# A change to a kernel

A Trainium2 kernel in raw Bass. Each change is traced through the code before it is run; then its result is given, and at the end why.

## The inputs

From the reference program:

~~~python
kernel_name = 'mk_decoder_preln_d2_seqx_r8_137bc7'
~~~

The reference program's inputs, by name, type and shape:

~~~text
x: float32 [2, 256, 128]
ctx_768: float32 [2, 512, 96]
L0_attn_mask: bool [256, 256]
L0_attn_Wq: float32 [128, 128]
L0_attn_Wk: float32 [128, 128]
L0_attn_Wv: float32 [128, 128]
L0_attn_Wout: float32 [128, 128]
L0_xattn_Wq: float32 [128, 512]
L0_xattn_Wk: float32 [96, 512]
L0_xattn_Wv: float32 [96, 512]
L0_xattn_Wout: float32 [512, 128]
L0_xattn_bout: float32 [128]
L0_ffn_g_info: float32 [12, 2, 128]
L0_ffn_W_qkv: float32 [128, 384]
L0_ffn_W_proj: float32 [128, 128]
L0_ffn_b_proj: float32 [128]
L1_attn_Wq: float32 [128, 128]
L1_attn_Wk: float32 [128, 128]
L1_attn_Wv: float32 [128, 128]
L1_attn_Wbeta: float32 [128, 16]
L1_attn_Wg: float32 [128, 128]
L1_attn_Wout: float32 [128, 128]
L1_attn_ln_g: float32 [128]
L1_attn_ln_b: float32 [128]
L1_xattn_Wq: float32 [128, 1024]
L1_xattn_Wk: float32 [96, 1024]
L1_xattn_Wv: float32 [96, 1024]
L1_xattn_Wo: float32 [1024, 128]
L1_xattn_bo: float32 [128]
L1_ffn_W_fc: float32 [512, 128]
L1_ffn_ln_w: float32 [512]
L1_ffn_ln_b: float32 [512]
L1_ffn_W_proj: float32 [128, 512]
~~~

## The kernel

This version passes the check below. Parts that the changes do not touch are left out, as marked.

~~~python
from contextlib import ExitStack
import numpy as np
import concourse.bass as bass
from concourse import mybir
ALU = mybir.AluOpType
ACT = mybir.ActivationFunctionType
AX = mybir.AxisListType.X
F32 = mybir.dt.float32
F16 = mybir.dt.float16
P = 128
B = 2
S = 256
T = B * S
NT = T // P
D = 128
SC = 512
DC = 96
NC_T = B * SC // P
REG = 5
H16 = 16
LN_EPS = 1e-5
LN_EXP = "natural_log_exp_and_others"
BIG = 32768.0
C_ID, C_MASK = 0, 128
M_NQ, M_NK, M_BIASK, M_BLK = 0, 1, 2, 3
NCF = C_MASK + 8
R_SEL, R_POS, R_NEG = 0, 8 * 128, 9 * 128
NCH = 10 * 128
# ... lines 29 to 45 left out
class Phase:
    def __init__(self, name, heads, dh, first_unit, first_slot, wide):
        self.name, self.heads, self.dh = name, heads, dh
        self.small = dh == 8
        self.hu = 4 if self.small else 2
        self.U = heads // self.hu
        self.scale = dh ** -0.5
        self.unit0, self.chunk0 = first_unit, first_slot
        self.ahead = [(wide.name, "k", u, i) for u in range(3) for i in range(2)] if wide else []
        self.before, self.after = [], []
        self.order = []
        self.slots = []
        self.plan(wide)
    def values(self, a, b):
        return [(self.name, "v", 0, i) for i in range(a, b)]
    def plan(self, wide):
        U = self.U
# ... lines 63 to 103 left out
INPUTS = {
# ... lines 105 to 113 left out
def decoder(nc, g, cf, ch, out):
# ... lines 115 to 117 left out
    A0 = Phase("attn0", 16, 8, 0, 0, X0)
    phases = [A0, X0, F0, Y1]
    by_name = {ph.name: ph for ph in phases}
    X0.before = X0.values(0, 5)
    F0.before, F0.after, Y1.before = Y1.values(3, 7), Y1.values(7, 11), Y1.values(11, 13)
    aux_index = {job: i for i, job in enumerate(
        job for ph in phases for job in ph.before + ph.order + ph.after)}
    def freed(*job):
        return f"aux_free{aux_index[job] % 3}", aux_index[job] // 3 + 1
    with ExitStack() as ctx:
        def sb(name, shape, dt=F32):
            return ctx.enter_context(nc.sbuf_tensor(name, shape, dt))
        sems = {}
        def sem(name):
            if name not in sems:
                sems[name] = ctx.enter_context(nc.semaphore(name))
            return sems[name]
        cst = sb("cst", [P, NCF])
        csth = sb("csth", [P, NCH], F16)
        ident = cst[:, C_ID:C_ID + P]
        def col(i):
            return cst[:, C_MASK + i:C_MASK + i + 1]
# ... lines 140 to 148 left out
        ctxT = sb("ctxT", [DC, NC_T * P])
        wa = {n: sb("wa_" + n, [P, D]) for n in ("q", "k", "v")}
        wqkv = sb("wqkv", [P, 3 * D])
        WR = {(f, n): sb(f"wr_{f}_{n}", [P, 4 * P]) for f in ("attn0", "mixer") for n in "qk"}
# ... lines 153 to 157 left out
        wo2 = {"cross0": sb("wo_c0", [P, 4, D]), "cross1": sb("wo_c1", [P, 8, D])}
# ... lines 159 to 171 left out
        V = sb("V", [P, NC_T, 1024])
# ... lines 173 to 178 left out
        zn = sb("zn", [P, 8, T])
# ... lines 180 to 192 left out
        NR = 4 * B * REG
# ... lines 194 to 211 left out
        def room(i):
            if i < 8:
                return zn[:, i, :]
            if i < 12:
                return V8[:, i - 8, :, :].rearrange("p h c -> p (h c)")
            return Pr[:, (i - 12) // 2, (i - 12) % 2 * 512:(i - 12) % 2 * 512 + 512]
        Preg = zn[0:4 * REG, 0:4, :].rearrange("p u (b s) -> p (u b) s", b=B)
        ctx_tok = Pr[:, 0, 0:NC_T * DC].rearrange("p (a c) -> p a c", c=DC)
        PS = ctx.enter_context(nc.psum_tensor("PS", [P, 6, 512], F32))
        SC3 = PS[:, 0:3, :]
        AUX = PS[:, 3:6, :]
        SCR, WORK = PS[:, 0:4, :], PS[:, 4:6, :]
        ACC = ctx.enter_context(nc.psum_tensor("ACC", [P, 2, 512], F32))
# ... lines 225 to 227 left out
        for ph in phases:
# ... lines 229 to 238 left out
        for ph in phases:
# ... lines 240 to 244 left out
        def turn_tiles(part):
            return range(NT) if part == 2 else range(2 * part, 2 * part + 2)
        def d_half(i, part):
            return room(10).bitcast(F16)[:, part * T:(part + 1) * T] if i == 0 else hi[:, part, :]
        def h_half(t, part):
            return room(8 + t % 2).bitcast(F16)[:, part * 512:(part + 1) * 512]
        def split_h(dve, v, t):
            dve.wait_ge(sem("hT_high"), t + 1)
            v.tensor_tensor(h_half(t, 1), WORK[:, t % 2, :], h_half(t, 0), ALU.subtract).then_inc(sem("hT_split"), 1)
        den_count = {(ph.name, a): ph.chunk0 // 2 + a + 1 for ph in phases for a in range(2 * ph.U)}
        z_count = {(ph.name, a): k * 8 + a + 1 for k, ph in enumerate((A0, F0)) for a in range(8)}
        def wait_free(engine, *job):
            name, count = freed(*job)
            engine.wait_ge(sem(name), count)
        block = ctx.enter_context(nc.Block())
        @block.sync
        def _(sp):
            def load(dst, src, name, n=1):
                sp.dma_start(dst, src).then_inc(sem(name), 16)
            def bcast(v):
                return v.unsqueeze(0).to_broadcast([P, v.shape[0]])
# ... lines 266 to 287 left out
            def rows(ph, u, part):
                wait_free(sp, ph.name, "turn", u, part)
                name, _ = row_waits[ph.name, u, part]
                cols = slice(turn_tiles(part)[0] * P, (turn_tiles(part)[-1] + 1) * P)
                for j in range(ph.hu):
                    dst = Qr[32 * j + 24:32 * j + 25, u % 3, j, cols] if ph.small else \
                        Q2[64 - 64 * j:65 - 64 * j, u % 3, j, cols]
                    sp.dma_start(dst, mrow[j:j + 1, (ph.unit0 + u) % 2, cols]).then_inc(sem(name), 16)
# ... lines 296 to 312 left out
            for ph in phases:
                if ph is F0:
                    sp.wait_ge(sem("x_done"), 2)
                    load(wfc[:], g["f_Wfc"].rearrange("(a p) d -> p a d", p=P), "wf_in")
                    load(wpj[:], g["f_Wpj"], "wf_in")
                    load(lnw1[:], bcast(g["f_lnw"]), "wf_in")
                    load(lnb1[:], bcast(g["f_lnb"]), "wf_in")
                for name, kind, u, i in ph.order:
                    if kind == "turn":
                        rows(ph, u, i)
                    elif not by_name[name].small and (kind, i) in (("k", 1), ("q", 0)):
                        place(by_name[name], kind, u)
            sp.wait_ge(sem("y_done"), 1)
# ... lines 326 to 328 left out
        def _(pool):
            done = {}
            def alone(ins, name):
                done[name] = done.get(name, 0) + 1
                ins.then_inc(sem(name), 1)
                pool.wait_ge(sem(name), done[name])
# ... lines 335 to 343 left out
            def delta_sums():
                by_tok = lambda r: r.rearrange("p (t d) -> p t d", t=NT)
                pool.wait_ge(sem("wd_in"), 16 * 8)
                pool.wait_ge(sem("d_gate"), 1)
                pool.wait_ge(sem("d_turned"), 4)
                for i, w in enumerate((lng, lnb)):
                    nc.gpsimd.tensor_tensor(by_tok(room(4 + i)), by_tok(room(3)), w[:].unsqueeze(1).to_broadcast([P, NT, D]),
                                            ALU.mult).then_inc(sem("gates_set"), 1)
                for j in range(1, 8):
                    pool.wait_ge(sem("d_prod"), j + 1)
                    before = room(12) if j == 1 else room(0)
                    alone(nc.gpsimd.tensor_tensor(room(0), before, room(12 + j % 2), ALU.add), "d_sum")
            for ph in phases:
                if ph is Y1:
                    delta_sums()
                for c in range(0 if ph.small else 4 * ph.U):
                    n = ph.chunk0 + c
                    a = n // 2
                    if a >= 2 and n % 2 == 0:
                        pool.wait_ge(sem("den_ready"), a - 1)
                    pool.wait_ge(sem("exp_done"), 2 * n + 2)
                    p = Pr[:, n % 3, :].rearrange("p (k hq) -> p k hq", k=2)
                    t = Psum[:, a % 2, :]
# ... lines 367 to 371 left out
            for t in range(NT):
                pool.wait_ge(sem("h_scaled"), t + 1)
                h = room(2 * t + 1)
                nc.gpsimd.tensor_tensor(h, h, lnb1[:], ALU.add).then_inc(sem("h_norm"), 1)
        @block.tensor
        def _(pe):
            mm = nc.tensor.matmul
            def norm_transpose(n, jobs=()):
                for job in jobs:
                    aux(job)
                pe.wait_ge(sem("xn_done"), n + 1)
                for t in range(NT):
                    last = nc.tensor.transpose(SCR[:, 1, t * P:(t + 1) * P], xn[:, t, :], ident)
                last.then_inc(sem("xnT_ready"), 1)
                pe.wait_ge(sem("xnT_done"), n + 1)
                for job in jobs[-3:]:
                    wait_free(pe, *job)
            def aux(job):
                name, kind, u, i = job
                ph = by_name[name]
                n = aux_index[job]
                dst = AUX[:, n % 3, :]
                if n >= 3:
                    pe.wait_ge(sem(f"aux_free{n % 3}"), n // 3)
                if kind in "kq" and ph.small:
                    classes = ph.name == "mixer"
                    last = mm(dst, WR[ph.name, kind][:, u * P:(u + 1) * P], xnT[:], start=True, stop=not classes)
                    if classes:
                        if u == 0 and kind == "k":
                            pe.wait_ge(sem("cls_done"), 1)
                        rows = cls_k if kind == "k" else cls_q
                        for c, r in enumerate((R_POS, R_NEG)):
                            last = mm(dst, csth[0:1, r:r + P], rows[0:1, c, :, :].rearrange("p b s -> p (b s)"),
                                      start=False, stop=(c == 1))
                elif kind == "k":
                    last = mm(dst, wk2[ph.name][:, u * P:(u + 1) * P], ctxT[:, i * SC:(i + 1) * SC], start=True, stop=True)
                elif kind == "q":
                    last = mm(dst, wq2[ph.name][:, u * P:(u + 1) * P], xnT[:], start=True, stop=True)
                elif kind == "v":
                    t, half = divmod(i, ph.heads // 8)
                    last = mm(dst, ctxT[:, t * P:(t + 1) * P], wv2[ph.name][:, half * 512:(half + 1) * 512],
                              start=True, stop=True)
                elif kind == "max":
                    if i == 0:
                        prepared(ph, u)
                    t, b = i // 2, i // 4
                    if ph.small:
                        for e in range(2):
                            j = 2 * (i % 2) + e
                            last = mm(dst[:, e * S:(e + 1) * S], Qr[:, u % 3, j, t * P:(t + 1) * P],
                                      Kr[:, u, b * S:(b + 1) * S], start=True, stop=True)
                    else:
                        last = mm(dst, Q1[:, u % 3, i % 2, t * P:(t + 1) * P],
                                  K1[:, u % 3, i % 2, b * SC:(b + 1) * SC], start=True, stop=True)
                elif kind == "tg":
                    pe.wait_ge(sem("abs_sums"), 2)
                    last = mm(dst[:, 0:2], ones[:], gam[:, 0:2], start=True, stop=True)
                elif kind == "tt":
                    pe.wait_ge(sem("ternary"), i + 1)
                    w = wpj[:] if i else wfc[:].rearrange("p a b -> p (a b)")
                    for a in range(4):
                        last = nc.tensor.transpose(dst[:, a * P:(a + 1) * P], w[:, a * P:(a + 1) * P], ident)
                elif kind == "rs":
                    wait_free(pe, name, "k", u, 0)
                    pe.wait_ge(sem("qx_done"), 1)
                    for b in range(B):
                        last = mm(dst[0:4 * REG, b * S:(b + 1) * S], Qx[:, b, u, :, :].rearrange("p j r -> p (j r)"),
                                  Kr[:, u, b * S:(b + 1) * S], start=True, stop=True)
                elif kind == "rt":
                    pe.wait_ge(sem("reg_exp"), 4)
                    for ub in range(8):
                        for k in range(2):
                            c = (ub * 2 + k) * 4 * REG
                            last = nc.tensor.transpose(dst[:, c:c + 4 * REG], Preg[:, ub, k * P:(k + 1) * P],
                                                       ident[0:4 * REG, 0:4 * REG])
                elif kind == "rv":
                    wait_free(pe, name, "rt", 0, 0)
                    for b in range(B):
                        for k in range(2):
                            for j in range(4):
                                last = mm(dst[32 * j:32 * j + 32, b * REG:(b + 1) * REG], V8[:, 2 * b + k, 4 * u + j, :],
                                          PregT[:, (u * B + b) * 2 + k, j * REG:(j + 1) * REG],
                                          start=(k == 0), stop=(k == 1), tile_position=(0, 32 * j))
                elif kind == "rz":
                    for w in (2 * i, 2 * i + 1):
                        wait_free(pe, name, "rv", w, 0)
                    for ub in range(4 * i, 4 * i + 4):
                        last = nc.tensor.transpose(dst[0:REG, (ub % 4) * P:(ub % 4 + 1) * P],
                                                   Zreg[:, ub * REG:(ub + 1) * REG], ident)
                else:
                    end = 8 if i == 2 else 4 * i + 4
                    for last_max in range(end - 3, end):
                        wait_free(pe, name, "max", u, last_max)
                    for t in turn_tiles(i):
                        last = nc.tensor.transpose(dst[0:ph.hu, t * P:(t + 1) * P],
                                                   mx[:, u % 2, t, 0:ph.hu], ident)
                last.then_inc(sem("aux_ready"), 1)
            def prepared(ph, u):
                if ph.small:
                    wait_free(pe, ph.name, "k", u, 0)
                    wait_free(pe, ph.name, "q", u, 0)
                else:
                    for kind in "kq":
                        name, count = place_count[ph.name, kind, u]
                        pe.wait_ge(sem(name), count)
                    wait_free(pe, ph.name, "q", u, 0)
            def scores(ph, s, half):
                u, c = divmod(s, 4)
                b, k = c // 2, c % 2
                n = ph.chunk0 + s
                m = 2 * n + half
                if m >= 3:
                    pe.wait_ge(sem("exp_done"), m - 2)
                if half == 0 and (c == 0 or (c == 2 and u == 0)):
                    name, count = row_waits[ph.name, u, 2 if u else b]
                    pe.wait_ge(sem(name), count)
                if half == 0 and c == 0:
                    prepared(ph, u)
                dst = SC3[:, m % 3, :]
                if ph.small:
                    last = mm(dst, Kr[:, u, b * S + k * P:b * S + (k + 1) * P],
                              Qr[:, u % 3, 2 * half:2 * half + 2, b * S:(b + 1) * S], start=True, stop=True)
                else:
                    keys = slice(b * SC + (2 * k + half) * P, b * SC + (2 * k + half + 1) * P)
                    for h in range(2):
                        for first, (K_, Q_) in enumerate(((K1, Q1), (K2, Q2))):
                            last = mm(dst[:, h * S:(h + 1) * S], K_[:, u % 3, h, keys],
                                      Q_[:, u % 3, h, b * S:(b + 1) * S], start=(first == 0), stop=(first == 1))
                last.then_inc(sem("scores_ready"), 1)
            def values(ph, s, half):
                u, c = divmod(s, 4)
                b, k = c // 2, c % 2
                n = ph.chunk0 + s
                a = n // 2
                pe.wait_ge(sem("exp_done"), 2 * n + 1 + half)
                if half == 0:
                    if k == 0 and a >= 2:
                        pe.wait_ge(sem("norm_done"), a - 1)
                    if s == 0 and not ph.small:
                        for i in range(3):
                            wait_free(pe, ph.name, "v", 0, NC_T * ph.heads // 8 - 3 + i)
                if ph.small:
                    if half == 0:
                        return
                    if s == 0:
                        pe.wait_ge(sem("v8_done"), 1 if ph is A0 else 2)
                    for j in range(4):
                        last = mm(ACC[32 * j:32 * j + 32, a % 2, 0:S], V8[:, 2 * b + k, 4 * u + j, :],
                                  Pr[:, n % 3, j * S:(j + 1) * S], start=(k == 0), stop=(k == 1),
                                  tile_position=(0, 32 * j))
                else:
                    kk = half
                    kt = 2 * k + kk
                    for h in range(2):
                        last = mm(ACC[64 * h:64 * h + 64, a % 2, 0:S],
                                  V[:, b * 4 + kt, (2 * u + h) * 64:(2 * u + h + 1) * 64],
                                  Pr[:, n % 3, (2 * kk + h) * S:(2 * kk + h + 1) * S],
                                  start=(kt == 0), stop=(kt == 3), tile_position=(0, 64 * h))
                if half == 1:
                    last.then_inc(sem("values_done"), 1)
            def select(ph, a):
                n = ph.chunk0 // 2 + a
                if ph.small:
                    pe.wait_ge(sem("z_copied"), z_count[ph.name, a])
                    for t in range(2):
                        last = nc.tensor.transpose(ACC[:, n % 2, S + t * P:S + (t + 1) * P],
                                                   Zs[:, n % 2, t * P:(t + 1) * P], ident)
                else:
                    pe.wait_ge(sem("sums_done"), sum_count[2 * n + 1])
                    for h in range(2):
                        last = mm(ACC[64 * h:64 * h + 64, n % 2, S:2 * S], ones[:, 0:64],
                                  Psum[:, n % 2, h * S:(h + 1) * S], start=True, stop=True,
                                  tile_position=(0, 64 * h))
                last.then_inc(sem("den_ready"), 1)
            def run_units(ph):
                for job in ph.head:
                    aux(job)
                for slot in ph.slots:
                    jobs = list(slot["aux"])
                    parts = []
                    if slot["main"] is not None:
                        parts += [(scores, slot["main"], 0), (scores, slot["main"], 1)]
                    if slot["pv"] is not None:
                        parts += [(values, slot["pv"], 0), (values, slot["pv"], 1)]
                    while parts or jobs:
                        if parts:
                            f, s, half = parts.pop(0)
                            f(ph, s, half)
                        if jobs:
                            aux(jobs.pop(0))
                    if slot["select"] is not None:
                        select(ph, slot["select"])
                for job in ph.order[-3:]:
                    wait_free(pe, *job)
            def project_out(ph, w):
                a = (ph.chunk0 + 4 * ph.U) // 2
                pe.wait_ge(sem("norm_done"), a)
                if ph.name == "mixer":
                    pe.wait_ge(sem("regs_merged"), 1)
                if ph.small:
                    for t in range(NT):
                        last = nc.tensor.transpose(SCR[:, 1, t * P:(t + 1) * P],
                                                   zt[:, t, :, :].rearrange("p h d -> p (h d)"), ident)
                    last.then_inc(sem("zT_ready"), 1)
                    pe.wait_ge(sem("zT_done"), 1 if ph.name == "attn0" else 2)
                    for t in range(NT):
                        last = mm(SCR[:, 0, t * P:(t + 1) * P], xnT[:, t * P:(t + 1) * P], w, start=True, stop=True)
                    last.then_inc(sem("out_ready"), 1)
                    return
                for t in range(NT):
                    for u in range(ph.U):
                        last = mm(SCR[:, 0, t * P:(t + 1) * P], zn[:, u, t * P:(t + 1) * P], w[:, u, :],
                                  start=(u == 0), stop=(u == ph.U - 1))
                last.then_inc(sem("out_ready"), 1)
            def values_small(w, n):
                for t in range(NT):
                    last = mm(SCR[:, 2, t * P:(t + 1) * P], xnT[:, t * P:(t + 1) * P], w, start=True, stop=True)
                last.then_inc(sem("v8_ready"), 1)
            pe.wait_ge(sem("cst_in"), 16)
            norm_transpose(0)
            pe.wait_ge(sem("ctx_in"), 16)
            for t in range(NC_T):
                last = nc.tensor.transpose(ACC[0:DC, t // 4, (t % 4) * P:(t % 4 + 1) * P], ctx_tok[:, t, :], ident)
            last.then_inc(sem("ctxT_ready"), 1)
            pe.wait_ge(sem("wa_in"), 48)
            pe.wait_ge(sem("ctxT_done"), 1)
            values_small(wa["v"][:], 0)
            pe.wait_ge(sem("wr_done"), 1)
            pe.wait_ge(sem("cross0_w_in"), 16 * 5)
            run_units(A0)
            pe.wait_ge(sem("wo8_in"), 32)
            project_out(A0, wo8["attn0"][:])
            norm_transpose(1, X0.before)
            pe.wait_ge(sem("ones_set"), 2)
            pe.wait_ge(sem("x_done"), 1)
            run_units(X0)
            project_out(X0, wo2["cross0"])
            pe.wait_ge(sem("cross1_w_in"), 16 * 5)
            norm_transpose(2, F0.before)
            pe.wait_ge(sem("wm_in"), 48)
            pe.wait_ge(sem("x_done"), 2)
            for t in range(NT):
                last = mm(SCR[:, 0, t * P:(t + 1) * P], xnT[:, t * P:(t + 1) * P], wqkv[:, 0:D], start=True, stop=True)
            last.then_inc(sem("qtok_ready"), 1)
            values_small(wqkv[:, 2 * D:3 * D], 1)
            pe.wait_ge(sem("sim_done"), 1)
            for t in range(NT):
                last = nc.tensor.transpose(ACC[0:1, 0, t * P:(t + 1) * P], sim[:, t:t + 1], ident)
            last.then_inc(sem("simrow_ready"), 1)
            pe.wait_ge(sem("wr_done"), 2)
            pe.wait_ge(sem("xreg_done"), 1)
            pe.wait_ge(sem("csth_in"), 16)
            qx_out = SCR[:, 1, 0:NR].rearrange("p (b u r) -> p b u r", b=B, u=4)
            for u in range(4):
                mm(qx_out[:, :, u, :], WR["mixer", "q"][:, u * P:(u + 1) * P], xreg[:], start=True, stop=False)
                last = mm(qx_out[:, :, u, :], csth[0:1, R_NEG:R_NEG + P], negx[:], start=False, stop=True)
            last.then_inc(sem("qx_ready"), 1)
            run_units(F0)
            project_out(F0, wo8["mixer"][:])
            norm_transpose(3, F0.after)
            pe.wait_ge(sem("wd_in"), 16 * 8)
            pe.wait_ge(sem("x_done"), 3)
            def by_token(dst, w, width):
                for t in range(NT):
                    last = mm(dst[:, t * width:(t + 1) * width], xnT[:, t * P:(t + 1) * P], w, start=True, stop=True)
                last.then_inc(sem("d_proj"), 1)
            by_token(SCR[:, 0, :], wd["k"][:], P)
            by_token(SCR[:, 1, :], wd["q"][:], P)
            by_token(SCR[:, 3, :], wbeta[:], H16)
            by_token(SCR[:, 2, :], wd["v"][:], P)
            by_token(ACC[:, 0, :], wd["g"][:], P)
            for i, (src, dst) in enumerate(((4, WORK[:, 0, :]), (5, WORK[:, 1, :]), (14, ACC[:, 1, :]), (15, SCR[:, 3, :]))):
                pe.wait_ge(sem("d_token"), i + 1)
                for t in range(NT):
                    last = nc.tensor.transpose(dst[:, t * P:(t + 1) * P], room(src)[:, t * P:(t + 1) * P], ident)
                last.then_inc(sem("d_turned"), 1)
            pe.wait_ge(sem("d_split"), 2)
            pe.wait_ge(sem("csth_in"), 16)
            def spread(i, j):
                if j >= 2:
                    pe.wait_ge(sem("d_kfree" if i == 0 else "d_prod"), j - 1)
                if i == 1 and j == 1:
                    pe.wait_ge(sem("d_terms"), 2)
                for part in range(2):
                    last = mm(SCR[:, 2 * i + j % 2, :], csth[:, R_SEL + j * P:R_SEL + (j + 1) * P],
                              d_half(i, part), start=(part == 0), stop=(part == 1))
                last.then_inc(sem("d_spread_k" if i == 0 else "d_spread_q"), 1)
# ... lines 659 to 662 left out
            for t in range(NT):
                last = nc.tensor.transpose(WORK[:, 1, t * P:(t + 1) * P], room(0)[:, t * P:(t + 1) * P], ident)
            last.then_inc(sem("d_o_ready"), 1)
            pe.wait_ge(sem("d_y"), 1)
            for t in range(NT):
                last = nc.tensor.transpose(ACC[:, 1, t * P:(t + 1) * P], room(1)[:, t * P:(t + 1) * P], ident)
            last.then_inc(sem("d_yT_ready"), 1)
            pe.wait_ge(sem("d_yT"), 1)
            for t in range(NT):
                last = mm(SCR[:, 0, t * P:(t + 1) * P], room(2)[:, t * P:(t + 1) * P], wd["o"][:], start=True, stop=True)
            last.then_inc(sem("out_ready"), 1)
            norm_transpose(4, Y1.before)
            pe.wait_ge(sem("x_done"), 4)
            run_units(Y1)
            project_out(Y1, wo2["cross1"])
            norm_transpose(5)
            pe.wait_ge(sem("x_split"), 1)
            for i in range(2):
                wait_free(pe, "cross1", "tt", 0, i)
            for t in range(NT):
                for part in range(2):
                    last = mm(SCR[:, t, :], hi[:, part, t * P:(t + 1) * P],
                              fcT[:].rearrange("p a b -> p (a b)"), start=(part == 0), stop=(part == 1))
                last.then_inc(sem("h_ready"), 1)
            def turn_hidden(t):
                pe.wait_ge(sem("h_norm"), t + 1)
                if t >= 2:
                    pe.wait_ge(sem("hT_split"), t - 1)
                for a in range(4):
                    last = nc.tensor.transpose(WORK[:, t % 2, a * P:(a + 1) * P],
                                               room(2 * t + 1)[:, a * P:(a + 1) * P], ident)
                last.then_inc(sem("hT_ready"), 1)
            turn_hidden(0)
            for t in range(NT):
# ... lines 697 to 699 left out
                for a in range(4):
                    for part in range(2):
                        last = mm(ACC[:, 1, t * P:(t + 1) * P], h_half(t, part)[:, a * P:(a + 1) * P],
                                  pjT[:, a, :], start=(a == 0 and part == 0), stop=(a == 3 and part == 1))
                last.then_inc(sem("h_out" if t < NT - 1 else "out_ready"), 1)
        @block.scalar
        def _(act):
            A = nc.scalar.activation
            wide_sums = [0]
            def inv_root(n, jobs=()):
                for job in jobs[:1]:
                    aux(job)
                act.wait_ge(sem("var_done"), n + 1)
                A(rt1[:], rt2[:], ACT.Ln).then_inc(sem("act_ln"), 1)
                act.wait_ge(sem("act_ln"), n + 1)
                A(rstd[:], rt1[:], ACT.Exp, scale=-0.5).then_inc(sem("root_done"), 1)
                for job in jobs[1:]:
                    aux(job)
            def norm_copy(n):
                act.wait_ge(sem("xnT_ready"), n + 1)
                A(xnT[:], SCR[:, 1, :], ACT.Identity).then_inc(sem("xnT_done"), 1)
            def aux(job):
                name, kind, u, i = job
                ph = by_name[name]
                if kind in ("rs", "rt"):
                    if kind == "rt" or u >= 1:
                        w = u - 1 if kind == "rs" else 3
                        wait_free(act, name, "rs", w, 0)
                        p = Preg[:, 2 * w:2 * w + 2, :]
                        A(p, p, ACT.Exp, scale=ph.scale).then_inc(sem("reg_exp"), 1)
                if kind not in ("turn", "k", "q", "v", "tt"):
                    return
                n = aux_index[job]
                src = AUX[:, n % 3, :]
                act.wait_ge(sem("aux_ready"), n + 1)
                if kind == "turn":
                    gu = ph.unit0 + u
                    if gu >= 2:
                        prev = ph if u >= 2 else phases[phases.index(ph) - 1]
                        pu = u - 2 if u >= 2 else prev.U - 2 + u
                        for part in ((0, 1) if pu == 0 else (2,)):
                            sent, count = row_waits[prev.name, pu, part]
                            act.wait_ge(sem(sent), count)
                    cols = slice(turn_tiles(i)[0] * P, (turn_tiles(i)[-1] + 1) * P)
                    A(mrow[0:ph.hu, gu % 2, cols], src[0:ph.hu, cols], ACT.Identity,
                      scale=-1.0).then_inc(sem(f"aux_free{n % 3}"), 1)
                elif kind == "tt":
                    A((pjT if i else fcT)[:].rearrange("p a b -> p (a b)"), src,
                      ACT.Identity).then_inc(sem(f"aux_free{n % 3}"), 1)
                elif kind == "v":
                    t, half = divmod(i, ph.heads // 8)
                    A(V[:, t, half * 512:(half + 1) * 512], src, ACT.Identity).then_inc(sem(f"aux_free{n % 3}"), 1)
                elif ph.small:
                    before = [j for j in prep_jobs[:hi_count[job] - 1] if j[1] == kind and by_name[j[0]].small]
                    if before:
                        wait_free(act, *before[-1])
                    bias = col(M_BIASK) if kind == "k" else 0.0
                    A(hi[:, "kq".index(kind), :], src, ACT.Identity, bias=bias).then_inc(sem("hi_done"), 1)
                else:
                    bi = big_index[name, u]
                    if bi >= 2:
                        pp, pu = big_units[bi - 2]
                        if kind == "k":
                            placed, count = place_count[pp.name, kind, pu]
                            act.wait_ge(sem(placed), count)
                        else:
                            wait_free(act, pp.name, "q", pu, 0)
                    dst = Kh[:, bi % 2, i * SC:(i + 1) * SC] if kind == "k" else Qh[:, bi % 2, :]
                    A(dst, src, ACT.Identity).then_inc(sem("hi_done"), 1)
            def run_units(ph):
                for job in ph.head:
                    aux(job)
                for slot in ph.slots:
                    jobs = list(slot["aux"])
                    for half in range(0 if slot["main"] is None else 2):
                        n = ph.chunk0 + slot["main"]
                        m = 2 * n + half
                        act.wait_ge(sem("scores_ready"), m + 1)
                        if n >= 3 and half == 0:
                            act.wait_ge(sem("values_done"), n - 2)
                            if n - 3 in sum_count:
                                act.wait_ge(sem("sums_done"), sum_count[n - 3])
                        A(Pr[:, n % 3, half * 512:(half + 1) * 512], SC3[:, m % 3, :],
                          ACT.Exp, scale=ph.scale).then_inc(sem("exp_done"), 1)
                        for job in jobs[half:half + 1]:
                            aux(job)
                    for job in jobs[2 if slot["main"] is not None else 0:]:
                        aux(job)
                    if slot["select"] is not None and not ph.small:
                        a = slot["select"]
                        n = ph.chunk0 // 2 + a
                        act.wait_ge(sem("den_ready"), den_count[ph.name, a])
                        if n >= 2:
                            act.wait_ge(sem("norm_done"), n - 1)
                        A(Zs[:, n % 2, 0:S], ACC[:, n % 2, S:2 * S], ACT.Ln).then_inc(sem("den_ln"), 1)
                        wide_sums[0] += 1
                        act.wait_ge(sem("den_ln"), wide_sums[0])
                        A(Zs[:, n % 2, S:2 * S], Zs[:, n % 2, 0:S], ACT.Exp, scale=-1.0).then_inc(sem("den_inverted"), 1)
            def project_copy(n):
                act.wait_ge(sem("zT_ready"), n)
                A(xnT[:], SCR[:, 1, :], ACT.Identity).then_inc(sem("zT_done"), 1)
            def values_small(n):
                act.wait_ge(sem("v8_ready"), n + 1)
                act.wait_ge(sem("v8_set"), 1)
                A(V8[:].rearrange("p t h c -> p (t h) c")[:, :, 0:8],
                  SCR[:, 2, :].rearrange("p (a d) -> p a d", d=8), ACT.Identity).then_inc(sem("v8_done"), 1)
            nc.scalar.preload_act_table_set(LN_EXP)
            inv_root(0)
            norm_copy(0)
            act.wait_ge(sem("ctxT_ready"), 1)
            A(ctxT[:], ACC[0:DC, :, :].rearrange("p a b -> p (a b)"), ACT.Identity).then_inc(sem("ctxT_done"), 1)
            values_small(0)
            act.wait_ge(sem("ctxT_done"), 1)
            run_units(A0)
            project_copy(1)
            inv_root(1, X0.before)
            norm_copy(1)
            run_units(X0)
            inv_root(2, F0.before)
            norm_copy(2)
            act.wait_ge(sem("qtok_ready"), 1)
            A(room(1), SCR[:, 0, :], ACT.Square).then_inc(sem("qsq_done"), 1)
            act.wait_ge(sem("norms2"), 1)
            A(n2[:], n2[:], ACT.Sqrt).then_inc(sem("norms"), 1)
            A(gn[:, 0, :], gn[:, 0, :], ACT.Sqrt).then_inc(sem("norms"), 1)
            nc.scalar.preload_act_table_set(LN_EXP)
            values_small(1)
            act.wait_ge(sem("xnT_done"), 3)
            A(xreg[:].rearrange("p (b r) -> p b r", b=B), xnT[:].rearrange("p (b s) -> p b s", b=B)[:, :, 0:REG],
              ACT.Identity).then_inc(sem("xreg_done"), 1)
            act.wait_ge(sem("qx_ready"), 1)
            A(qxh[:], SCR[:, 1, 0:NR], ACT.Identity).then_inc(sem("qxh_done"), 1)
            run_units(F0)
            project_copy(2)
            inv_root(3, F0.after)
            norm_copy(3)
            for i in range(2):
# ... lines 837 to 844 left out
            gate = room(3)
            A(gate, ACC[:, 0, :], ACT.Exp, scale=-1.0).then_inc(sem("d_egate"), 1)
            act.wait_ge(sem("d_egate"), 1)
            A(gate, gate, ACT.Ln, bias=1.0).then_inc(sem("d_egate"), 1)
            act.wait_ge(sem("d_egate"), 2)
            A(gate, gate, ACT.Exp, scale=-1.0).then_inc(sem("d_egate"), 1)
            for i in range(2):
                act.wait_ge(sem("d_turned"), i + 1)
                A(d_half(i, 0), WORK[:, i, :], ACT.Identity).then_inc(sem("d_high"), 1)
            for i, (dst, src) in enumerate(((room(2), ACC[:, 1, :]), (room(1), SCR[:, 3, :]))):
                act.wait_ge(sem("d_turned"), i + 3)
                A(dst, src, ACT.Identity).then_inc(sem("d_terms"), 1)
            for j in range(8):
                act.wait_ge(sem("d_kk"), j + 1)
                A(room(8 + j % 2), room(8 + j % 2), ACT.Identity, bias=1.0).then_inc(sem("d_decay"), 1)
            act.wait_ge(sem("d_var"), 1)
            A(rt1[:], rt2[:], ACT.Ln).then_inc(sem("d_ln"), 1)
            act.wait_ge(sem("d_ln"), 1)
            A(rstd[:], rt1[:], ACT.Exp, scale=-0.5).then_inc(sem("d_rstd"), 1)
            act.wait_ge(sem("d_yT_ready"), 1)
            A(room(2), ACC[:, 1, :], ACT.Identity).then_inc(sem("d_yT"), 1)
            inv_root(4, Y1.before)
            norm_copy(4)
# ... lines 868 to 870 left out
            act.wait_ge(sem("xnT_done"), 6)
            A(hi[:, 0, :], xnT[:], ACT.Identity).then_inc(sem("x_high"), 1)
            for t in range(NT):
                act.wait_ge(sem("h_ready"), t + 1)
# ... lines 875 to 880 left out
            for t in range(NT):
                act.wait_ge(sem("hT_ready"), t + 1)
                if t >= 2:
                    act.wait_ge(sem("h_out"), t - 1)
                A(h_half(t, 0), WORK[:, t % 2, :], ACT.Identity).then_inc(sem("hT_high"), 1)
        @block.vector
        def _(dve):
            v = nc.vector
            chain, wide_sums = [0], [0]
            def then(ins):
                chain[0] += 1
                ins.then_inc(sem("dve_step"), 1)
                dve.wait_ge(sem("dve_step"), chain[0])
            def refine():
                then(v.tensor_tensor(rt1[:], rstd[:], rstd[:], ALU.mult))
                then(v.tensor_tensor(rt1[:], rt1[:], rt2[:], ALU.mult))
                then(v.tensor_scalar(rt1[:], rt1[:], -0.5, 1.5, ALU.mult, ALU.add))
                then(v.tensor_tensor(rstd[:], rstd[:], rt1[:], ALU.mult))
            def variance(src, ready, name):
                for t in range(NT):
                    if ready:
                        dve.wait_ge(sem(ready), t + 1)
                    last = v.bn_stats(stats[:, t, :], src(t))
                then(last)
                for t in range(NT):
                    last = v.bn_aggr(mv[:, t, :], stats[:, t, :])
                then(last)
                v.tensor_scalar(rt2[:], mv[:, :, 1], LN_EPS, None, ALU.add).then_inc(sem(name), 1)
            def layer_norm(n):
                variance(lambda t: x[:, t, :], None, "var_done")
                dve.wait_ge(sem("root_done"), n + 1)
                refine()
                for t in range(NT):
                    last = v.tensor_scalar(xn[:, t, :], x[:, t, :], mv[:, t, 0:1], rstd[:, t:t + 1],
                                           ALU.subtract, ALU.mult)
                last.then_inc(sem("xn_done"), 1)
            def aux(job):
# ... lines 918 to 924 left out
                    dve.wait_ge(sem("aux_ready"), n + 1)
                if kind == "max":
                    dve.wait_ge(sem("aux_ready"), n + 1)
                    t = i // 2
                    if ph.small:
                        e = 2 * (i % 2)
                        last = v.tensor_reduce(mx[:, u % 2, t, e:e + 2], src.rearrange("p (a s) -> p a s", a=2), AX, ALU.max)
# ... lines 932 to 953 left out
                else:
                    dve.wait_ge(sem("hi_done"), hi_count[job])
                    if ph.small and kind == "k":
                        last = v.scalar_tensor_tensor(Kr[:, u, :], hi[:, 0, :], col(M_NK), src, ALU.mult, ALU.add)
                    elif ph.small:
                        then(v.scalar_tensor_tensor(qn[:], hi[:, 1, :], col(M_NQ), src, ALU.mult, ALU.add))
                        for j in range(4):
                            last = v.tensor_scalar(Qr[:, u % 3, j, :], qn[:], col(M_BLK + j), None, ALU.mult)
                    else:
                        bi = big_index[name, u]
                        e = bi % 2
                        if kind == "q" and bi >= 2:
                            pp, pu = big_units[bi - 2]
                            placed, count = place_count[pp.name, "q", pu]
# ... lines 968 to 978 left out
            def norm(ph, a, part):
                n = ph.chunk0 // 2 + a
                u, b = divmod(a, 2)
                if part == 0:
                    if n >= 2:
                        dve.wait_ge(sem("norm_done"), n - 1)
                    dve.wait_ge(sem("values_done"), ph.chunk0 + 2 * a + 2)
                    v.tensor_copy(Zs[:, n % 2, 0:S], ACC[:, n % 2, 0:S]).then_inc(sem("z_copied"), 1)
                    return
                if not ph.small:
                    dst, t, r = zn[:, u, b * S:(b + 1) * S], Zs[:, n % 2, 0:S], Zs[:, n % 2, S:2 * S]
                    wide_sums[0] += 1
                    dve.wait_ge(sem("den_inverted"), wide_sums[0])
                    then(v.tensor_tensor(t, ACC[:, n % 2, S:2 * S], r, ALU.mult))
                    then(v.tensor_tensor(dst, ACC[:, n % 2, 0:S], r, ALU.mult))
                    v.scalar_tensor_tensor(dst, t, 2.0, dst, ALU.subtract, ALU.mult).then_inc(sem("norm_done"), 1)
                    return
                dve.wait_ge(sem("den_ready"), den_count[ph.name, a])
                z = ACC[:, n % 2, S:2 * S].rearrange("p (t j c) -> p t j c", t=2, j=4)
                r = rd8[:, n % 2, :, :]
                then(v.reciprocal(r, z[:, :, :, 8]))
                last = v.tensor_tensor(zt[:, 2 * b:2 * b + 2, 4 * u:4 * u + 4, :], z[:, :, :, 0:8],
                                       r.unsqueeze(3).to_broadcast([P, 2, 4, 8]), ALU.mult)
                last.then_inc(sem("norm_done"), 1)
            def ternary(s):
                w = {0: wfc[:].rearrange("p a b -> p (a b)"), 1: wpj[:]}
# ... lines 1005 to 1012 left out
                        wait_free(dve, "cross1", "tg", 0, 0)
                    else:
                        dve.wait_ge(sem("ternary"), 1)
                    then(v.tensor_scalar(room(8), w[i], gam[:, 4 + i:5 + i], None, ALU.is_lt))
                    v.scalar_tensor_tensor(w[i], w[i], gam[:, 2 + i:3 + i], room(8), ALU.is_gt,
                                           ALU.subtract).then_inc(sem("ternary"), 1)
            def run_units(ph):
                for job in ph.head:
                    aux(job)
                for slot in ph.slots:
                    for job in slot["aux"]:
                        aux(job)
                    if ph is Y1:
                        ternary(ph.slots.index(slot))
                    if slot["norm2"] is not None:
                        norm(ph, slot["norm2"], 1)
                    if slot["norm"] is not None:
                        norm(ph, slot["norm"], 0)
            def residual(n, bias=None, also=None, negative=False):
                if bias is not None:
                    then(v.tensor_tensor(x[:], x[:], bias[:].unsqueeze(1).to_broadcast([P, NT, D]), ALU.add))
                if also is not None:
                    then(v.tensor_tensor(x[:], x[:], also[:], ALU.add))
                dve.wait_ge(sem("out_ready"), n + 1)
                src = ACC[:, 1, :] if n == 5 else SCR[:, 0, :]
                last = v.tensor_tensor(x[:], x[:], src.rearrange("p (t d) -> p t d", d=D),
                                       ALU.subtract if negative else ALU.add)
                last.then_inc(sem("x_done" if n < 5 else "y_done"), 1)
                if n < 5:
                    dve.wait_ge(sem("x_done"), n + 1)
            def repeat(f, srcs, n):
                for which, src in srcs:
                    w = WR[f, which][:].rearrange("p (h r d) -> p h r d", h=16, r=4)
                    v.memset(w[:, :, 3, :], 0.0)
                    for r in range(3):
                        last = v.tensor_copy(w[:, :, r, :], src.rearrange("p (h d) -> p h d", h=16))
                last.then_inc(sem("wr_done"), 1)
            dve.wait_ge(sem("x_in"), 16)
            layer_norm(0)
            dve.wait_ge(sem("cst_in"), 16)
            dve.wait_ge(sem("wa_in"), 48)
            repeat("attn0", (("q", wa["q"][:]), ("k", wa["k"][:])), 0)
            run_units(A0)
            residual(0, also=xn)
            layer_norm(1)
            run_units(X0)
            dve.wait_ge(sem("cross0_w_in"), 16 * 5)
            residual(1, bias=bias_out["cross0"], negative=True)
            layer_norm(2)
            dve.wait_ge(sem("wm_in"), 48)
# ... lines 1063 to 1078 left out
            dve.wait_ge(sem("simrow_ready"), 1)
            sims = ACC[0:1, 0, :].rearrange("p (b s) -> p b s", b=B)
            for i, op in enumerate((ALU.min, ALU.max)):
                last = v.tensor_reduce(ext[:, i:i + 1], sims[:, :, REG:S], mybir.AxisListType.XY, op)
# ... lines 1083 to 1101 left out
            run_units(F0)
            dve.wait_ge(sem("norm_done"), F0.chunk0 // 2 + 8)
            for i in range(2):
                wait_free(dve, "mixer", "rz", 0, i)
# ... lines 1106 to 1136 left out
            dve.wait_ge(sem("d_egate"), 3)
            v.tensor_tensor(gate, gate, ACC[:, 0, :], ALU.mult).then_inc(sem("d_gate"), 1)
            def recur(j):
                dve.wait_ge(sem("d_decay"), j + 1)
# ... lines 1141 to 1197 left out
NAMES = {
# ... lines 1199 to 1209 left out
def kernel(**inputs):
# ... lines 1211 to 1216 left out
    for name in INPUTS:
        a = _np.ascontiguousarray(inputs[NAMES[name]])
        arrays[f"in_{name}_dram"] = a
        aps[name] = nc.dram_tensor(f"in_{name}_dram", a.shape, _mybir.dt.from_np(a.dtype), kind="ExternalInput").ap()
    consts = []
    for name, a in zip(("const32", "const16"), constants()):
        arrays[f"in_{name}_dram"] = a
        consts.append(nc.dram_tensor(f"in_{name}_dram", a.shape, _mybir.dt.from_np(a.dtype), kind="ExternalInput").ap())
    out = nc.dram_tensor("out_0_dram", (B, S, D), _mybir.dt.float32, kind="ExternalOutput").ap()
# ... lines 1226 to 1229 left out
~~~

## The check

Each version is built for the chip and then run in the instruction-level simulator with its race detector on. The run must end, and the outputs must be finite and agree with the reference within bounds. A version can fail by a data race, a semaphore race, a deadlock, NaN or inf, wrong values, a read of memory that it has not written, or a refusal by the build. The simulator fills memory that was never written with NaN and refuses most reads of bytes that still belong to an earlier tile.

## Change 1, to the kernel above

~~~diff
--- before.py
+++ after.py
@@ -404,6 +404,7 @@
                             last = mm(dst, csth[0:1, r:r + P], rows[0:1, c, :, :].rearrange("p b s -> p (b s)"),
                                       start=False, stop=(c == 1))
                 elif kind == "k":
+                    pe.wait_ge(sem("ctxT_done"), 1)
                     last = mm(dst, wk2[ph.name][:, u * P:(u + 1) * P], ctxT[:, i * SC:(i + 1) * SC], start=True, stop=True)
                 elif kind == "q":
                     last = mm(dst, wq2[ph.name][:, u * P:(u + 1) * P], xnT[:], start=True, stop=True)
@@ -543,8 +544,15 @@
                                   Psum[:, n % 2, h * S:(h + 1) * S], start=True, stop=True,
                                   tile_position=(0, 64 * h))
                 last.then_inc(sem("den_ready"), 1)
+            def turn_context():
+                pe.wait_ge(sem("ctx_in"), 16)
+                for t in range(NC_T):
+                    last = nc.tensor.transpose(ACC[0:DC, t // 4, (t % 4) * P:(t % 4 + 1) * P], ctx_tok[:, t, :], ident)
+                last.then_inc(sem("ctxT_ready"), 1)
             def run_units(ph):
                 for job in ph.head:
+                    if ph is A0 and job == ph.head[2]:
+                        turn_context()
                     aux(job)
                 for slot in ph.slots:
                     jobs = list(slot["aux"])
@@ -559,8 +567,16 @@
                             f(ph, s, half)
                         if jobs:
                             aux(jobs.pop(0))
+                    tail = ph.slots.index(slot) - 4 * ph.U if not ph.small else None
+                    if tail == 0:
+                        for job in ph.order[-3:]:
+                            wait_free(pe, *job)
+                        pe.wait_ge(sem("exp_done"), 2 * (ph.chunk0 + 4 * ph.U))
+                        project_units(ph, range(ph.U // 2))
                     if slot["select"] is not None:
                         select(ph, slot["select"])
+                    if tail == 1:
+                        project_units(ph, range(ph.U // 2, ph.U - 1))
                 for job in ph.order[-3:]:
                     wait_free(pe, *job)
             def project_out(ph, w):
@@ -578,23 +594,21 @@
                         last = mm(SCR[:, 0, t * P:(t + 1) * P], xnT[:, t * P:(t + 1) * P], w, start=True, stop=True)
                     last.then_inc(sem("out_ready"), 1)
                     return
-                for t in range(NT):
-                    for u in range(ph.U):
-                        last = mm(SCR[:, 0, t * P:(t + 1) * P], zn[:, u, t * P:(t + 1) * P], w[:, u, :],
+                project_units(ph, range(ph.U - 1, ph.U)).then_inc(sem("out_ready"), 1)
+            def project_units(ph, units):
+                pe.wait_ge(sem("norm_done"), ph.chunk0 // 2 + 2 * units[-1] + 2)
+                for u in units:
+                    for t in range(NT):
+                        last = mm(SCR[:, t, 0:P], zn[:, u, t * P:(t + 1) * P], wo2[ph.name][:, u, :],
                                   start=(u == 0), stop=(u == ph.U - 1))
-                last.then_inc(sem("out_ready"), 1)
+                return last
             def values_small(w, n):
                 for t in range(NT):
                     last = mm(SCR[:, 2, t * P:(t + 1) * P], xnT[:, t * P:(t + 1) * P], w, start=True, stop=True)
                 last.then_inc(sem("v8_ready"), 1)
             pe.wait_ge(sem("cst_in"), 16)
             norm_transpose(0)
-            pe.wait_ge(sem("ctx_in"), 16)
-            for t in range(NC_T):
-                last = nc.tensor.transpose(ACC[0:DC, t // 4, (t % 4) * P:(t % 4 + 1) * P], ctx_tok[:, t, :], ident)
-            last.then_inc(sem("ctxT_ready"), 1)
             pe.wait_ge(sem("wa_in"), 48)
-            pe.wait_ge(sem("ctxT_done"), 1)
             values_small(wa["v"][:], 0)
             pe.wait_ge(sem("wr_done"), 1)
             pe.wait_ge(sem("cross0_w_in"), 16 * 5)
@@ -768,6 +782,10 @@
                     A(dst, src, ACT.Identity).then_inc(sem("hi_done"), 1)
             def run_units(ph):
                 for job in ph.head:
+                    if ph is A0 and job == ph.head[2]:
+                        act.wait_ge(sem("ctxT_ready"), 1)
+                        A(ctxT[:], ACC[0:DC, :, :].rearrange("p a b -> p (a b)"),
+                          ACT.Identity).then_inc(sem("ctxT_done"), 1)
                     aux(job)
                 for slot in ph.slots:
                     jobs = list(slot["aux"])
@@ -806,10 +824,7 @@
             nc.scalar.preload_act_table_set(LN_EXP)
             inv_root(0)
             norm_copy(0)
-            act.wait_ge(sem("ctxT_ready"), 1)
-            A(ctxT[:], ACC[0:DC, :, :].rearrange("p a b -> p (a b)"), ACT.Identity).then_inc(sem("ctxT_done"), 1)
             values_small(0)
-            act.wait_ge(sem("ctxT_done"), 1)
             run_units(A0)
             project_copy(1)
             inv_root(1, X0.before)
@@ -1034,8 +1049,9 @@
                 if also is not None:
                     then(v.tensor_tensor(x[:], x[:], also[:], ALU.add))
                 dve.wait_ge(sem("out_ready"), n + 1)
-                src = ACC[:, 1, :] if n == 5 else SCR[:, 0, :]
-                last = v.tensor_tensor(x[:], x[:], src.rearrange("p (t d) -> p t d", d=D),
+                src = SCR[:, :, 0:D] if negative else (ACC[:, 1, :] if n == 5 else SCR[:, 0, :]).rearrange(
+                    "p (t d) -> p t d", d=D)
+                last = v.tensor_tensor(x[:], x[:], src,
                                        ALU.subtract if negative else ALU.add)
                 last.then_inc(sem("x_done" if n < 5 else "y_done"), 1)
                 if n < 5:
~~~

### Trace

1. The diff, in order.
- PE `aux`, wide `"k"` branch: adds `pe.wait_ge(sem("ctxT_done"), 1)`.
- PE `turn_context`: moves the context transposes (both ACC banks, `ctx_tok` in `Pr[:, 0]`, `ctxT_ready`) into A0's head, before `ph.head[2]`.
- PE `run_units`: at wide slots 4U and 4U+1 adds waits on `aux_free*` and `exp_done`, plus calls to `project_units`.
- PE `project_out`/`project_units`: the wide projection leaves `SCR[:, 0, t*P:...]` for `SCR[:, t, 0:P]`, t = 0..3. It is unit-outer and waits on `norm_done`.
- PE prologue: the old transposes and the `ctxT_done` wait go.
- ACT: the `ctxT` copy moves to before its own `head[2]`; a self-wait on `ctxT_done` goes.
- DVE `residual`: with `negative`, the source becomes `SCR[:, :, 0:D]`.

2. The context move. PE issues head[0] and head[1], waits `ctx_in` >= 16, makes the transposes, then increments `ctxT_ready`. ACT handles head[0] and head[1], then waits `ctxT_ready` >= 1. Could this be circular? That would need one of the first two jobs to be a wide `"k"` job waiting on `ctxT_done`. The head comes from `plan`, whose lines are partly left out, so its order and length are not settled here. If those two are small jobs, as A0's own first jobs would naturally be, PE does not wait on ACT there: the small branch contains no `ctxT_done` wait. No deadlock is shown.

3. Who reads `ctxT` without the removed wait? The wide `"k"` branch now has `pe.wait_ge(sem("ctxT_done"), 1)`. The `"v"` branch also reads `ctxT`. X0's first `"v"` jobs are issued in `norm_transpose(1, X0.before)`, after `run_units(A0)` in the PE queue. `A0.ahead` lists six cross0 `"k"` jobs if X0 is passed as `wide`, and the constructor call does pass X0. If `plan` places those in A0's order, PE has already seen `ctxT_done` by then. Closed to the extent the printed lines allow.

4. `ctx_tok` and ACC in the new position. `ctx_tok` lies in `Pr[:, 0]`, and the first exp, n = 0, overwrites it. That exp waits `scores_ready` >= 1, from a matmul issued after the head. The Trainium skill's PSUM page says matmuls start and complete in program order, so the transposes have finished reading. ACC is next written by `values`, after `exp_done` >= 2. That exp follows the `ctxT` copy in the ACT queue, a strict FIFO in the same skill. `values_small(w, 0)` writes bank 2 of SCR, not ACC. No fault found there.

5. Counts in the slot tail, for X0. `wo_c0` is `[P, 4, D]`, so U = 4 and 4U = 16. At tail 0, PE waits the frees of `ph.order[-3:]`, then `exp_done` >= 2*(chunk0 + 16), exactly the last exp of the phase, which releases SC3 banks 0-2. `project_units(ph, range(2))` waits `norm_done` >= chunk0//2 + 2*1 + 2 = chunk0//2 + 4, so units 0 and 1 are normalized. At tail 1, `range(2, 3)` waits chunk0//2 + 6, covering unit 2. `project_out` does unit 3 at chunk0//2 + 8. Each of units 0, 1, 2 and 3 appears once, provided `slots` has index 17. For Y1, U = 8: `range(4)`, `range(4, 7)` and `range(7, 8)`. Whether the selects for those norms lie before the tail depends on `plan`, which is partly left out.

6. Accumulation groups. Unit 0 starts banks 0, 1, 2 and 3 with `start=True`; later units add to the same columns 0:128. Each t has its own bank, so no `start` clears another group's written bits, as the zero-region rule of the Trainium skill requires. The intervening `select` writes ACC. If all ordered aux jobs are issued by tail 0, nothing in the phase disturbs bank 3. The sums are sound up to `out_ready`.

7. Operand shape. DVE reads `SCR[:, :, 0:D]` as [128, 4, 128], matching `x[:]`. It is one PSUM input with an SBUF partner, which is legal for VectorE. The wide operand now spans banks 0 to 3 and becomes readable after `out_ready`.

8. What reuses bank 3? `SCR = PS[:, 0:4, :]` and `AUX = PS[:, 3:6, :]`, so `SCR[:, 3, :]` is `AUX[:, 0, :]`. After X0 the PE queue reads:
`project_out(X0, wo2["cross0"])`, `pe.wait_ge(sem("cross1_w_in"), 16 * 5)`, `norm_transpose(2, F0.before)`.
`norm_transpose` runs `for job in jobs: aux(job)` before `pe.wait_ge(sem("xn_done"), n + 1)`. `F0.before = Y1.values(3, 7)` is four jobs with consecutive aux indices N, N+1, N+2 and N+3. Among the first three, one has n % 3 == 0, and its `dst = AUX[:, 0, :]` is bank 3 in full, 512 columns.

9. Does that job wait for the residual's read? Its only wait is `pe.wait_ge(sem(f"aux_free{n % 3}"), n // 3)`, the release of job n-3. `aux_index` runs over before, order, after. X0.after is empty, so N-3, N-2 and N-1 are `X0.order[-3:]`, already released at tail 0 and waited again at the end of `run_units`. The wait is met at once. The `"v"` branch adds none: it goes straight to `mm(dst, ctxT[...], wv2[...], start=True, stop=True)`. `cross1_w_in` is a weight load; the printed waits do not tie it to `x_done`.

10. The other side. DVE, in `residual(1, bias=bias_out["cross0"], negative=True)`, waits `out_ready` >= 2, then reads all four banks, and only on completion increments `x_done` to 2. PE first waits `x_done` >= 2 after `norm_transpose(2, F0.before)`, and `xn_done` >= 3 also comes after the jobs. Could ACT supply the order indirectly? `inv_root(2, F0.before)` takes `jobs[:1]` before `var_done`, and the rest after the root. Those releases gate only a fourth job reusing the first job's bank; the first job on bank 3 is among the first three and needs none of them. So nothing orders the PE write of bank 3 with the DVE read of `SCR[:, 3, 0:D]`. Before the change only bank 0 was read, which AUX does not share.

11. Severity. All four 32-partition quadrants are written and read, so a simultaneous access is a bank collision by the PSUM page of the Trainium skill. If the write lands first, tokens of t = 3 receive V projections instead. The other phase end is quieter: Y1's `norm_transpose(5)` has no jobs, and its wait on `xn_done` precedes bank 1's transposes.

12. Weighing. The hidden plan leaves small doubts about the head and tail placement, but the printed lines already give an unordered pair on bank 3 just after cross0, independent of the remainder of the aux index. Wrong values would be a consequence of that race. The forecast is a data race between the PE value projection in `AUX[:, 0, :]` and the DVE residual reading `SCR[:, :, 0:D]`.

Verdict before the run: it fails with a data race (chance of passing: 4 in 100).

### Result

The version failed with a data race.

~~~text
PsumBankConflict: PSUM bank conflict (core 0): DVE READ(PS) and the earlier PE WRITE(PS) both use PSUM bank 3, partitions 0-31, and nothing orders them: the earlier instruction is PE instruction #521 and engine DVE is only synchronized with PE instructions through #520.
Prior Instruction I-1500 :  PE Matmult wait:S[aux_free0]>=34 out=[dt.float32@PS_set+1536:[[3072, 128], [1, 512]]] in=[dt.float32@wv_c1_set+512:[[1024, 96], [1, 512]], dt.float32@ctxT_set+128:[[1024, 96], [1, 128]]] start_tensor_calc=True stop_tensor_calc=True tile_size=(128, 128) tile_position=(0, 0)  update:S[aux_ready]++1
Current Instruction I-4586 : DVE TensorTensor wait:S[out_ready]>=2 out=[dt.float32@x_set:[[512, 128], [1, 512]]] in=[dt.float32@x_set:[[512, 128], [1, 512]], dt.float32@PS_set:[[3072, 128], [512, 4], [1, 128]]] op=AluOpType.subtract  update:S[x_done]++1
~~~

## Trying a fix

Steps 8 to 10 found it: I-1500 (PE #521) is the `F0.before` value matmul into bank 3, and I-4586 is `residual(1)` reading four banks. PE needs `x_done` >= 2 before those jobs; a wait there also covers a bank-3 job at any index.

~~~diff
--- before.py
+++ after.py
@@ -622,4 +622,5 @@
             project_out(X0, wo2["cross0"])
             pe.wait_ge(sem("cross1_w_in"), 16 * 5)
+            pe.wait_ge(sem("x_done"), 2)
             norm_transpose(2, F0.before)
             pe.wait_ge(sem("wm_in"), 48)
~~~

`x_done` reaches 2 only when the subtraction has completed, so the whole read precedes the value jobs. DVE needs only `out_ready` and weights before that increment, so no circular wait appears. Y1 ends with `norm_transpose(5)`, which has no jobs and waits `xn_done`. The remaining risk is a second fault in Y1: its partly hidden slot plan decides whether `ph.order[-3:]` is issued before the tail wait. That risk is moderate. Chance of passing: 85 in 100.

The patched version passed the check.

The run confirms that the wait cures the race, and that Y1's slot plan, which the forecast had to guess at, brings no second fault; the patched version was not run on a chip. It gives up the overlap of the four `F0.before` value jobs with the residual, and keeps the rest of the change. The later `pe.wait_ge(sem("x_done"), 2)` is now redundant. No other printed place needs the same wait.

## Why change 1 failed

The deciding rule is that two engines may not access one PSUM bank in the same quadrant at once. The message applies it, and the Trainium skill's PSUM page states it. Before the change the residual read only `SCR[:, 0, :]`, which AUX never touches, so the value jobs could run ahead of it safely.

That page measures a hardware error and wrong reads when TensorE writes and VectorE reads overlap on one bank and quadrant, so a chip would be harmed too (not run).

The trace in hindsight. The forecast was right, and by the true cause. Steps 8 to 10 decided it, and they hold: the shared bank 3, an `aux_free` wait already satisfied, and no wait on `x_done` before the value jobs. Step 8 placed the conflicting job among the first three; the message shows it is the very first, since 34 * 3 = 102 and the operands' offsets give i = 3. Steps 2, 3, 5 and 6 leaned partly on the left-out `plan` (head order, `ahead`, slot index 17, aux jobs done by the tail). The patched version keeps all of that code and passed, so the simulator accepts it; for the chip this is not run.

To carry over. When a change spreads a PSUM result over more banks of a view that overlaps another view, list the banks that the later reader now covers and find the wait that holds back the next writer of each, especially jobs issued before the consumer's semaphore is awaited.
